# A change to a kernel

A Trainium2 kernel in raw Bass. Each change is traced through the code before it is run; then its result is given, and at the end why.

## The inputs

From the reference program:

~~~python
kernel_name = 'mk_vit_tower_cls_d1_tok_img256_r4_bac19c'
~~~

The reference program's inputs, by name, type and shape:

~~~text
x: float32 [8, 64, 128, 64]
cls_tok: float32 [1, 1, 64]
L0_tok_W: float32 [64, 1152]
L0_attn_WQ: float32 [64, 64]
L0_attn_WK: float32 [64, 64]
L0_attn_WV: float32 [64, 64]
L0_ffn_Wr: float32 [64, 8]
L0_ffn_br: float32 [8]
L0_ffn_W1: float32 [8, 64, 64]
L0_ffn_b1: float32 [8, 64]
L0_ffn_g1: float32 [8, 64]
L0_ffn_be1: float32 [8, 64]
L0_ffn_m1: float32 [8, 64]
L0_ffn_v1: float32 [8, 64]
L0_ffn_W2: float32 [8, 64, 64]
L0_ffn_b2: float32 [8, 64]
L0_ffn_g2: float32 [8, 64]
L0_ffn_be2: float32 [8, 64]
L0_ffn_m2: float32 [8, 64]
L0_ffn_v2: float32 [8, 64]
L0_ffn_Wo: float32 [8, 64, 64]
L0_ffn_bo: float32 [8, 64]
~~~

## The kernel

This version passes the check below. Parts that the changes do not touch are left out, as marked.

~~~python
from contextlib import ExitStack
import numpy as np
import concourse.bass as bass
from concourse import mybir
F32 = mybir.dt.float32
F32R = mybir.dt.float32r
ALU = mybir.AluOpType
ACT = mybir.ActivationFunctionType
AX = mybir.AxisListType.X
NB, C, T, V = 8, 64, 128, 64
D = 64
NTOK = 16
PATCH = 16
STEP = 8
S = V * NTOK
NT = S // 128
# ... lines 17 to 19 left out
NEXP, NPAIR = 8, 4
CH = 512
QG = 4
SCALE = 1.0 / np.sqrt(D)
EPS_SUM = 1e-9
EPS_LN = 1e-5
# ... lines 26 to 43 left out
def tower(nc, x, cls_tok, tok_W, WQ, WK, WV, Wr, br, W1, b1, g1, be1, m1, v1,
          W2, b2, g2, be2, m2, v2, Wo, bo, ident_in, dft_in, out):
    ctx = ExitStack()
    def sb(name, shape, dt=F32):
        return ctx.enter_context(nc.sbuf_tensor(name, shape, dt))
    def pb(name, shape, dt=F32):
        return ctx.enter_context(nc.psum_tensor(name, shape, dt))
    def sem(name):
        return ctx.enter_context(nc.semaphore(name))
    with ctx:
        XW = sb("XW", [128, NPAIR * (S + 128)])
        X1 = sb("X1", [128, 4096])
        X = [x_[:, 0:4096].rearrange("p (j r v) -> p j r v", j=16, r=4) for x_ in (XW, X1)]
        WB = XW[:, 0:4096].rearrange("p (e s) -> p e s", e=NEXP)
        Z = sb("Z", [128, S])
# ... lines 59 to 62 left out
        e32 = [sb(f"e32_{i}", [128, NT, D]) for i in range(2)]
# ... lines 64 to 70 stand in the diff
        PT = [sb(f"PT{g}", [128, 4 * (g + 1), CH]) for g in range(2)]
        UT = sb("UT", [128, CH])
        half_m = UT
# ... lines 74 to 80 stand in the diff
        Wef = sb("Wef", [128, 5, 2, D])
# ... lines 82 to 86 left out
        c0B = sb("c0B", [128, D])
# ... lines 88 to 91 left out
        v0B = sb("v0B", [128, D])
        w00 = sb("w00", [128, 1])
        W1f = sb("W1f", [128, NEXP * D])
        W2f = sb("W2f", [128, NPAIR, D])
# ... lines 96 to 102 stand in the diff
        bnr = sb("bnr", [10 * NPAIR, 128])
        bn_s = sb("bn_s", [128, 2, NPAIR])
        bn_c = sb("bn_c", [128, 2, NPAIR])
        s1, c1 = bn_s[:, 0, :], bn_c[:, 0, :]
        onesf = sb("onesf", [128, 128])
        wob = sb("wob", [128, NT + 1, D])
# ... lines 109 to 112 left out
        r0max = sb("r0max", [128, NB])
# ... lines 114 to 116 left out
        cst = sb("cst", [128, 16])
        gl9 = sb("gl9", [128, 9, NEXP])
        gw9 = sb("gw9", [128, 9, NEXP])
        gs9 = sb("gs9", [128, 3, 9])
        f64 = sb("f64", [64, 128])
        clsS = sb("clsS", [8, 16])
        h2c = sb("h2c", [8, D])
        ccx = sb("ccx", [8, D])
        e2c = sb("e2c", [8, D])
        e2cT = sb("e2cT", [64, 8])
        h1c = sb("h1c", [128, NPAIR, 8])
        t2c = sb("t2c", [64, NEXP, 8])
        yTc = sb("yTc", [64, 8])
        Oc = sb("Oc", [8, D])
        Hs = H[:, 2:8, :].rearrange("p b n -> p (b n)")
        dgs, s2B = Hs[:, 0:CH], Hs[:, CH:CH + NPAIR * D]
        EPs = EP[:, :, :].rearrange("p a n -> p (a n)")
        Wraw = EPs[0:64, 768:768 + NRI * C].rearrange("p (g c) -> p g c", c=C)
        WTe = EPs[:, 1920:1920 + 640].rearrange("p (d g) -> p d g", d=D)
        WTo = EPs[:, 2560:2560 + 512].rearrange("p (d g) -> p d g", d=D)
        prE = prod[:, :, :, :].rearrange("p a b c -> p (a b c)")[:, 0:640].rearrange("p (d g) -> p d g", d=D)
# ... lines 138 to 155 stand in the diff
            sem(n) for n in "ld_first ld_w ld_ffn ld_bn st_cls".split())
        ld_x = [sem(f"ld_x{q}") for q in range(2)]
        wt_copied, evn_mul, evn_sum, odd_mul, odd_sum = (
            sem(n) for n in "wt_copied evn_mul evn_sum odd_mul odd_sum".split())
        y_ready, z_done, zt_ready, h_done = (
# ... lines 161 to 163 left out
        e_done, sr_ready, sr_done, r0_done = (
# ... lines 165 to 167 left out
        s_ready, max_done, negm_done, exp_done, tri_done, p_done, pt_ready, pt_done = (
            sem(n) for n in "s_ready max_done negm_done exp_done tri_done p_done pt_ready pt_done".split())
        u_ready, u_done, o_ready, p0_arg, p0_exp, p0_done, tot_done, rinv_done = (
            sem(n) for n in "u_ready u_done o_ready p0_arg p0_exp p0_done tot_done rinv_done".split())
        a0_done, ot_done, pv_done, pvs_done, h2_done = (
# ... lines 173 to 180 stand in the diff
            sem(n) for n in "l1_ready h1_done l2_ready t_done".split())
        l3_ready, y_done, tr_ready, oa_done, o_done, hw_done = (
# ... lines 183 to 200 stand in the diff
            engine, = (steps for steps in once.values() if step in steps)
            return [0, *(place + 1 for place, name in enumerate(engine) if name == step)][max(n, 0)]
        def up_to_last(batches):
            return min(batches, NB) if isinstance(batches, int) else batches
        def at(value):
            return max(value, 0) if isinstance(value, int) else value
        def bc(ap, n):
            return ap.unsqueeze(2).to_broadcast([ap.shape[0], ap.shape[1], n])
        def bct(ap, n):
            return ap.unsqueeze(1).to_broadcast([ap.shape[0], n, ap.shape[1]])
# ... lines 211 to 216 left out
        NCH = 12
        def place(t):
            return 2 * (t % QG) + t // QG
        block = ctx.enter_context(nc.Block())
        @block.sync
        def _(sp):
# ... lines 223 to 238 left out
            for half in range(2):
                sp.dma_start(W1f[64 * half:64 * half + 64, :].rearrange("p (e h) -> p e h", e=NEXP),
                               W1.rearrange("e d h -> d e h")).then_inc(ld_ffn, 16)
            for half in range(2):
                sp.dma_start(W2f[64 * half:64 * half + 64, :, :],
# ... lines 244 to 250 stand in the diff
                load_x(2 * j, 0)
                load_x(2 * j + 1, 1)
            def store(k, b, c):
                sp.wait_ge(o_done, at(k + 2))
                dst = out[bass.ds(b, 1), 1 + CH * c:1 + CH * (c + 1), :].rearrange("a (t p) d -> p (a t) d", p=128)
# ... lines 256 to 265 left out
        def _(pool):
            pool.memset(half_m[:, :], -0.5).then_inc(pool_steps, 1)
            pool.memset(onesf[:, :], 1.0).then_inc(pool_steps, 1)
            pool.memset(cst[:, :], 1.0 / NB).then_inc(pool_steps, 1)
# ... lines 270 to 276 stand in the diff
                pool.wait_ge(odd_sum, at(r))
                pool.tensor_tensor(prO, WTo, bct(dft[:, r, 2 * EVEN:NRI], D), ALU.mult).then_inc(odd_mul, 1)
# ... lines 279 to 326 left out
            def ln2_rstd(b):
                pool.wait_ge(n2_ss, at(b + 1))
                pool.sem_inc(passed_pool)
                pool.tensor_scalar(st2[:, 2, :], st2[:, 1, :], 1.0 / D, EPS_LN, ALU.mult, ALU.add).then_inc(n2_var, 1)
# ... lines 331 to 343 stand in the diff
            pool.wait_ge(pool_steps, nth("const_set", 4))
            ln1_rstd(0)
            tri(0, 0)
            def body(b, q, first=False, last=False):
                for t in range(NT):
# ... lines 349 to 352 left out
                    if not first:
                        if t == 2:
                            add_rest(b - 1, 1)
# ... lines 356 to 383 stand in the diff
            pool.wait_ge(dve_steps, nth("q_wbc", 1))
            pool.tensor_tensor(h2c[:, :], h2c[:, :], wob[0:8, NT, :], ALU.add).then_inc(hw_done, 1)
# ... lines 386 to 389 left out
        def _(act):
            def copy(dst, src):
                return act.activation(dst, src, ACT.Copy)
# ... lines 393 to 454 left out
            def class_exp(b, g):
                act.wait_ge(p0_arg, at(2 * b + g + 1))
# ... lines 457 to 463 stand in the diff
                act.wait_ge(e2t_ready, at(b + 1))
                copy(E2T[:, bass.ds(b, 1), :], M1[:, :].unsqueeze(1)).then_inc(e2t_done, 1)
# ... lines 466 to 480 left out
            def body(b, q, first=False, last=False, y_next=True):
                for t in range(NT):
# ... lines 483 to 500 left out
                    if not first:
                        if t == 1:
                            class_exp(b - 1, 1)
# ... lines 504 to 514 stand in the diff
                body(2 * j + 2, 0)
            body(NB - 3, 1)
# ... lines 517 to 580 stand in the diff
            dve.wait_ge(ld_w, 64)
            dve.reduce_sum(st[:, 0, 0:1], c0B[:, :], AX).then_inc(dve_steps, 1)
# ... lines 583 to 661 left out
            def o_norm(b, g):
                dve.wait_ge(o_ready, at(2 * b + g + 1))
                dve.wait_ge(h2_done, at(2 * b + g))
                dve.tensor_tensor(ot[:, :, :], M1[:, 0:QG * D].rearrange("p (t d) -> p t d", d=D), bc(pz[:, 3, :], D),
                                  ALU.mult).then_inc(ot_done, 1)
            def ln2_centre(b):
                dve.wait_ge(h2_done, at(2 * b + 2))
                dve.sem_inc(passed_dve)
                dve.reduce_sum(st2[:, 0, :], Hb(b), AX).then_inc(n2_sum, 1)
                dve.wait_ge(n2_sum, at(b + 1))
                dve.tensor_scalar(st2[:, 0, :], st2[:, 0, :], -1.0 / D, None, ALU.mult).then_inc(n2_mean, 1)
                dve.wait_ge(n2_mean, at(b + 1))
                dve.tensor_tensor(xc2[:, :, :], Hb(b), bc(st2[:, 0, :], D), ALU.add).then_inc(n2_cent, 1)
            def ln2_ss(b):
                dve.wait_ge(n2_sq, at(b + 1))
                dve.reduce_sum(st2[:, 1, :], e232[:, :, :], AX).then_inc(n2_ss, 1)
            def ln2_e(b):
                dve.wait_ge(n2_rstd, at(b + 1))
                dve.tensor_tensor(e2tok, xc2[:, :, :].rearrange("p (c i) d -> p c i d", c=2),
                                  st2[:, 3, :].rearrange("p (c i) -> p c i", c=2).unsqueeze(3).to_broadcast([128, 2, QG, D]),
                                  ALU.mult).then_inc(e2_done, 1)
            ln1_centre(0)
            ln1_ss(0, 0)
# ... lines 685 to 692 stand in the diff
                        smax(b, q, t + 1)
                    elif not last:
# ... lines 695 to 720 left out
                    if t == 6:
# ... lines 722 to 727 stand in the diff
                body(2 * j + 2, 0)
            body(NB - 1, 1, last=True)
# ... lines 730 to 768 stand in the diff
            dve.tensor_tensor(gl9[:, :, :], gl9[:, :, :], bc(gs9[:, 0, :], NEXP), ALU.subtract).then_inc(dve_steps, 1)
            dve.wait_ge(act_steps, nth("q_exp", 1))
# ... lines 771 to 773 left out
            dve.wait_ge(dve_steps, nth("q_rc", 1))
            dve.tensor_tensor(gw9[:, :, :], gl9[:, :, :], bc(gs9[:, 2, :], NEXP), ALU.mult).then_inc(dve_steps, 1)
# ... lines 776 to 798 stand in the diff
                dve.wait_ge(hw_done, at(2 * b + c + 2))
                dve.wait_ge(st_half[c], at(16 * b))
                y = (M0, M1)[c][:, :].rearrange("p (t s d) -> p t s d", s=2, d=D)
# ... lines 802 to 823 stand in the diff
            out_add(NB - 1, 1)
        @block.tensor
        def _(pe):
            ON = dict(start=True, stop=True)
# ... lines 828 to 919 left out
            def o_group(b, g):
                pe.wait_ge(u_done, at(2 * b + g + 1))
                for i in range(QG):
                    rows = slice(0, D if g == 0 and i == 0 else 128)
                    ins = pe.matmul(M1[:, D * i:D * i + D], UT[rows, 128 * i:128 * i + 128], WVT[rows, :], **ON)
                ins.then_inc(o_ready, 1)
            def e2_turn(b):
                pe.wait_ge(e2_done, at(b + 1))
                for i in range(QG):
                    ins = pe.transpose(M1[:, 128 * i:128 * i + 128], e232[:, 2 * i:2 * i + 2, :], ident[:, :])
                ins.then_inc(e2t_ready, 1)
# ... lines 931 to 950 left out
            for c in range(2):
                for s in range(2):
                    rows = slice(64 * s, 64 * s + 64)
# ... lines 954 to 962 left out
# ... lines 963 to 974 stand in the diff
                        score(b, q, t + 2)
                    if not last:
# ... lines 977 to 997 left out
                    if t == 4:
                        u_group(b, q, 0)
# ... lines 1000 to 1005 stand in the diff
                body(2 * j + 2, 0)
            body(NB - 3, 1)
# ... lines 1008 to 1071 stand in the diff
                if j == 0:
                    pe.wait_ge(o_done, at(2 * b + 1))
                pe.wait_ge(t_done, at(8 * b + 2 * j + 2))
# ... lines 1075 to 1081 stand in the diff
                pe.wait_ge(y_done, at(2 * b + c + 1))
# ... lines 1083 to 1130 stand in the diff
            turn_out(NB - 1, 1)
# ... lines 1132 to 1155 left out
~~~

## The check

Each version is built for the chip and then run in the instruction-level simulator with its race detector on. The run must end, and the outputs must be finite and agree with the reference within bounds. A version can fail by a data race, a semaphore race, a deadlock, NaN or inf, wrong values, a read of memory that it has not written, or a refusal by the build. The simulator fills memory that was never written with NaN and refuses most reads of bytes that still belong to an earlier tile. The race detector takes semaphore waits and drains, with what follows from them, as order. Queue order serves between TensorE's matmuls and transposes, except in the row-tile case below; on another engine it does not order a compute instruction's write after an earlier compute instruction's read, whatever the distance. It also counts as data races, when nothing orders them, two engines on one PSUM bank and 32-partition quadrant, reads included; two matmuls from different row tiles of one tiling mode into one bank and quadrant; and two Pool instructions in which different Q7 cores both read or both write the same 16 partitions, the cores being counted from each operand's start partition. A wait on an engine's compute instruction covers its earlier compute instructions. Most reads of SBUF or PSUM bytes last written under another tensor's name are refused, padding included.

## Change 1, to the kernel above

~~~diff
--- before.py
+++ after.py
@@ -64,7 +64,7 @@
         prod = sb("prod", [128, NT, 2, D])
         xc2 = sb("xc2", [128, NT, D])
         e232 = sb("e232", [128, NT, D])
-        feat = sb("feat", [128, NT, D])
+        facc = sb("facc", [128, 1, CH])
         eT = [sb(f"eT{i}", [128, CH]) for i in range(2)]
         G = [sb(f"G{i}", [128, S]) for i in range(2)]
         EP = sb("EP", [128, 3, S])
@@ -74,7 +74,8 @@
         pv = sb("pv", [128, QG, D])
         ot = sb("ot", [128, QG, D])
         E2T = sb("E2T", [128, NB, CH])
-        h1 = sb("h1", [128, 2, NPAIR, CH])
+        h1 = [h_.rearrange("p (c a s) -> p c a s", c=2, a=NPAIR)
+              for h_ in (sb("h1", [128, 2 * NPAIR * CH])[:, :], X1[:, :])]
         t2b = sb("t2b", [128, NPAIR, CH])
         ident = sb("ident", [128, 128])
         dft = sb("dft", [128, 5, NRI])
@@ -96,7 +97,7 @@
         Wof = sb("Wof", [128, NEXP, D])
         c2sel = sb("c2sel", [64, NEXP * NEXP])
         negc2 = sb("negc2", [128, NEXP])
-        Wr_s = sb("Wr_s", [64, NEXP])
+        WrB = sb("WrB", [128, 2 * NEXP])
         bo_s = sb("bo_s", [NEXP, D])
         brB = sb("brB", [128, NEXP])
         bn = sb("bn", [128, 5, 2, NPAIR])
@@ -138,18 +139,17 @@
         prO = Z[:, 0:512].rearrange("p (d g) -> p d g", d=D)
         sumE = e232[:, 0:5, :]
         sumO = xc2[:, 0:5, :]
-        FT = Z[0:64, :]
         wT = EPs[0:NEXP, 0:9 * 128]
         gx = [EPs[:, 1152:2176].rearrange("p (t n) -> p t n", t=NT), prod[:, :, :, :].rearrange("p t s d -> p t (s d)")]
         e2tok = e232[:, :, :].rearrange("p (i c) d -> p c i d", c=2)
-        ftok = feat[:, :, :].rearrange("p (c i) d -> p c i d", c=2)
         O32 = [xc[:, QG * i:QG * i + QG, :] for i in range(2)]
-        t2 = [(EPs[:, CH * e:CH * e + CH] if e < 4 else t2b[:, e - 4, :]) for e in range(NEXP)]
+        t2 = [[PT[1][:, e, :] for e in range(NEXP)],
+              [(EPs[:, CH * e:CH * e + CH] if e < 4 else t2b[:, e - 4, :]) for e in range(NEXP)]]
         yT = [UT, Z[:, 0:CH]]
         Sp = [pb(f"Sp{i}", [128, 2 * CH]) for i in range(2)]
         PTp = [pb(f"PTp{i}", [128, CH]) for i in range(2)]
-        M0 = pb("M0", [128, CH])
-        M1 = pb("M1", [128, CH])
+        MM = pb("MM", [128, 2 * CH])
+        M0, M1 = MM[:, 0:CH], MM[:, CH:2 * CH]
         L1p = [[Sp[i][:, CH * c:CH * c + CH] for c in range(2)] for i in range(2)]
         L2p = [PTp[0], PTp[1]]
         ld_first, ld_w, ld_ffn, ld_bn, st_cls = (
@@ -173,8 +173,8 @@
             sem(n) for n in "a0_done ot_done pv_done pvs_done h2_done".split())
         n2_sum, n2_mean, n2_cent, n2_sq, n2_ss, n2_var, n2_rstd = (
             sem(n) for n in "n2_sum n2_mean n2_cent n2_sq n2_ss n2_var n2_rstd".split())
-        e2_done, feat_done, e2t_ready, e2t_done = (
-            sem(n) for n in "e2_done feat_done e2t_ready e2t_done".split())
+        e2_done, facc_done, e2t_ready, e2t_done = (
+            sem(n) for n in "e2_done facc_done e2t_ready e2t_done".split())
         passed_pool, passed_dve = (
             sem(n) for n in "passed_pool passed_dve".split())
         l1_ready, h1_done, l2_ready, t_done = (
@@ -183,18 +183,18 @@
             sem(n) for n in "l3_ready y_done tr_ready oa_done o_done hw_done".split())
         st_half = [sem(f"st_half{c}") for c in range(2)]
         once = {
-            "pool_steps": """const_set const_set const_set const_set ag_z c_var c_rstd bn_var bn_m bn_rstd bn_scale bn_ms bn_shift
+            "pool_steps": """const_set const_set const_set const_set ag_z wr_z c_var c_rstd bn_var bn_m bn_rstd bn_scale bn_ms bn_shift
                 bn_c2z bn_diag bn_w2
                 k_h1 k_h2 k_var k_rstd""".split(),
             "act_steps": """a_copied a_copied a_copied a_copied bn_Tc c_sq c_e0Tc c_vecc c_vecc c_ag c_ag
                 bn_row bn_neg bn_neg bn_c2 bn_c2
-                k_exp k_sq k_eTc q_fc q_fc q_cmc q_exp q_wTc q_wTc q_wTc q_bcc q_bcc q_bcc q_bcc
+                k_exp k_sq k_eTc q_cmc q_exp q_bcc q_bcc q_bcc q_bcc q_wTc q_wTc
                 c_h1 c_h1 c_h1 c_h1 c_y""".split(),
-            "dve_steps": """c_sum c_mean c_cent wef_done wef_done c_ss c_e0 c_w00p c_w00 bn_bo
+            "dve_steps": """c_sum c_mean c_cent wef_done wef_done c_ss c_e0 c_w00p c_w00
                 k_max k_max2 k_neg k_p0 k_tot k_rc k_a0 k_sum k_mean k_cent k_ss k_e2
-                q_lgb q_mx q_sub q_sum q_rc q_w q_gx q_gx q_gx q_gx q_wbc c_t""".split(),
-            "pe_steps": """wraw_T wraw_T wraw_T bn_T a_ready c_e0T c_vec bn_rows bn_c2wo k_r0T q_fT q_fT k_eT q_cm q_lg
-                q_wT q_wT q_wT q_bc q_bc q_bc q_bc q_wb c_l1 c_l2 c_l3 c_tr""".split(),
+                bn_bo q_lga q_lgb q_mx q_sub q_sum q_rc q_w q_gx q_gx q_gx q_gx q_wbc c_t""".split(),
+            "pe_steps": """wraw_T wraw_T wraw_T bn_T a_ready c_e0T c_vec bn_rows k_r0T k_eT q_lf q_lg
+                q_bc q_bc q_bc q_bc q_wT q_wb c_l1 c_l2 c_l3 c_tr""".split(),
         }
         pool_steps, act_steps, dve_steps, pe_steps = (sem(engine) for engine in once)
         def nth(step, n):
@@ -244,7 +244,9 @@
                                W2.rearrange("(a s) h k -> s h a k", s=2)[half, :, :, :]).then_inc(ld_ffn, 16)
             for half in range(2):
                 sp.dma_start(Wof[64 * half:64 * half + 64, :, :], Wo.rearrange("e h k -> h e k")).then_inc(ld_ffn, 16)
-            sp.dma_start(Wr_s[:, :], Wr).then_inc(ld_ffn, 16)
+            sp.wait_ge(pool_steps, nth("wr_z", 1))
+            for c in range(2):
+                sp.dma_start(WrB[64 * c:64 * c + 64, NEXP * c:NEXP * c + NEXP], Wr).then_inc(ld_ffn, 16)
             sp.dma_start(bo_s[:, :], bo).then_inc(ld_ffn, 16)
             sp.dma_start(brB[:, :], br.rearrange("(a e) -> a e", a=1).to_broadcast([128, NEXP])).then_inc(ld_ffn, 16)
             with sp.Fori(1, NB // 2) as j:
@@ -270,7 +272,8 @@
             pool.wait_ge(pool_steps, nth("const_set", 3))
             pool.memset(cst[:, 8:16], -0.5).then_inc(pool_steps, 1)
             pool.memset(agT[:, :], 0.0).then_inc(pool_steps, 1)
-            pool.memset(feat[:, :, :], 0.0).then_inc(feat_done, 1)
+            pool.memset(WrB[:, :], 0.0).then_inc(pool_steps, 1)
+            pool.memset(facc[:, :, :], 0.0).then_inc(facc_done, 1)
             pool.wait_ge(ld_first, 48)
             pool.wait_ge(wt_copied, 3)
             for r in range(5):
@@ -331,13 +334,13 @@
                 pool.wait_ge(n2_var, at(b + 1))
                 pool.sem_inc(passed_pool)
                 pool.tensor_tensor(st2[:, 3, :], st2[:, 2, :], cst[:, 8:8 + NT], ALU.pow).then_inc(n2_rstd, 1)
-            def ln2_feat(b):
-                pool.wait_ge(e2_done, at(b + 1))
+            def feat_sum(b):
+                pool.wait_ge(e2t_done, at(b + 1))
                 pool.sem_inc(passed_pool)
-                pool.wait_ge(feat_done, at(b + 1))
+                pool.wait_ge(facc_done, at(b + 1))
                 pool.sem_inc(passed_pool)
-                pool.tensor_tensor(ftok, ftok, e2tok, ALU.add).then_inc(feat_done, 1)
-            pool.wait_ge(ld_ffn, 16 * 9)
+                pool.tensor_tensor(facc[:, :, :], facc[:, :, :], E2T[:, bass.ds(b, 1), :], ALU.add).then_inc(facc_done, 1)
+            pool.wait_ge(ld_ffn, 16 * 10)
             pool.wait_ge(act_steps, nth("bn_row", 1))
             pool.tensor_tensor(W2f[:, :, :], W2f[:, :, :], s2B.rearrange("p (a n) -> p a n", a=NPAIR),
                                ALU.mult).then_inc(pool_steps, 1)
@@ -356,28 +359,32 @@
                         if t == 5:
                             ln2_rstd(b - 1)
                         if t == 7:
-                            ln2_feat(b - 1)
+                            feat_sum(b - 1)
                     if not last:
                         if t == 1:
                             ln1_rstd(b + 1)
                     if t == 6:
                         add_rest(b, 0)
+                    if t == 5 and last:
+                        class_h()
+            def class_h():
+                pool.wait_ge(dve_steps, nth("k_a0", 1))
+                pool.tensor_tensor(ccx[:, :], v0B[0:8, :], clsS[:, 6:7].to_broadcast([8, D]), ALU.mult).then_inc(pool_steps, 1)
+                pool.wait_ge(pool_steps, nth("k_h1", 1))
+                pool.tensor_tensor(h2c[:, :], ccx[:, :], c0B[0:8, :], ALU.add).then_inc(pool_steps, 1)
+            def class_rstd():
+                pool.wait_ge(dve_steps, nth("k_ss", 1))
+                pool.tensor_scalar(clsS[:, 10:11], clsS[:, 9:10], 1.0 / D, EPS_LN, ALU.mult, ALU.add).then_inc(pool_steps, 1)
+                pool.wait_ge(pool_steps, nth("k_var", 1))
+                pool.tensor_tensor(clsS[:, 11:12], clsS[:, 10:11], cst[0:8, 8:9], ALU.pow).then_inc(pool_steps, 1)
             body(0, 0, first=True)
             with pool.Fori(0, NB // 2 - 1) as j:
                 body(2 * j + 1, 1)
                 body(2 * j + 2, 0)
             body(NB - 1, 1, last=True)
+            class_rstd()
             add_rest(NB - 1, 1)
             ln2_rstd(NB - 1)
-            ln2_feat(NB - 1)
-            pool.wait_ge(dve_steps, nth("k_a0", 1))
-            pool.tensor_tensor(ccx[:, :], v0B[0:8, :], clsS[:, 6:7].to_broadcast([8, D]), ALU.mult).then_inc(pool_steps, 1)
-            pool.wait_ge(pool_steps, nth("k_h1", 1))
-            pool.tensor_tensor(h2c[:, :], ccx[:, :], c0B[0:8, :], ALU.add).then_inc(pool_steps, 1)
-            pool.wait_ge(dve_steps, nth("k_ss", 1))
-            pool.tensor_scalar(clsS[:, 10:11], clsS[:, 9:10], 1.0 / D, EPS_LN, ALU.mult, ALU.add).then_inc(pool_steps, 1)
-            pool.wait_ge(pool_steps, nth("k_var", 1))
-            pool.tensor_tensor(clsS[:, 11:12], clsS[:, 10:11], cst[0:8, 8:9], ALU.pow).then_inc(pool_steps, 1)
             def resid(b, c):
                 hb = Hb(b, QG * c, QG)
                 pool.tensor_tensor(hb, hb, wob[:, QG * c:QG * c + QG, :], ALU.add).then_inc(hw_done, 1)
@@ -457,7 +464,6 @@
                 act.activation(pz[:, 1, :], pz[:, 0, :], ACT.Exp).then_inc(p0_exp, 1)
             def ln2_sq(b):
                 act.wait_ge(n2_cent, at(b + 1))
-                act.wait_ge(feat_done, at(b + 1))
                 act.wait_ge(e2t_ready, at(b))
                 act.activation(e232[:, :, :], xc2[:, :, :], ACT.Square).then_inc(n2_sq, 1)
             def e2t_copy(b):
@@ -504,11 +510,23 @@
                             u_copy(b - 1, 1)
                         if t == 4:
                             ln2_sq(b - 1)
+                        if t == 7 and last:
+                            act.wait_ge(dve_steps, nth("k_cent", 1))
+                            act.activation(e2c[:, :], ccx[:, :], ACT.Square).then_inc(act_steps, 1)
                         if t == 7:
                             e2t_copy(b - 1)
                     if t == 5:
                         class_exp(b, 0)
                         u_copy(b, 0)
+                    if t == 3 and last:
+                        act.wait_ge(dve_steps, nth("k_neg", 1))
+                        act.activation(clsS[:, 3:4], clsS[:, 2:3], ACT.Exp).then_inc(act_steps, 1)
+            def h1_pair(b, p):
+                for c in range(2):
+                    act.wait_ge(l1_ready, at(8 * b + 2 * p + c + 1))
+                    act.wait_ge(l2_ready, at(8 * (b - 1) + 2 * p - 6))
+                    act.activation(h1[b % 2][:, c, p, :], L1p[p % 2][c], ACT.Relu, bias=c1[:, p:p + 1],
+                                   scale=s1[:, p:p + 1]).then_inc(h1_done, 1)
             body(0, 0, first=True)
             with act.Fori(0, NB // 2 - 2) as j:
                 body(2 * j + 1, 1)
@@ -517,64 +535,56 @@
             body(NB - 2, 0, y_next=False)
             body(NB - 1, 1, last=True, y_next=False)
             b = NB - 1
+            class_exp(b, 1)
             pt_copy(b, NT - 1)
+            h1_pair(0, 0)
+            h1_pair(0, 1)
             u_copy(b, 1)
-            class_exp(b, 1)
-            act.wait_ge(dve_steps, nth("k_neg", 1))
-            act.activation(clsS[:, 3:4], clsS[:, 2:3], ACT.Exp).then_inc(act_steps, 1)
+            h1_pair(0, 2)
+            h1_pair(0, 3)
+            h1_pair(1, 0)
             ln2_sq(b)
+            act.wait_ge(pe_steps, nth("k_eT", 1))
+            copy(e2cT[:, :], M0[0:64, 128:136]).then_inc(act_steps, 1)
+            copy(f64[:, :], M0[0:64, 144:272]).then_inc(act_steps, 1)
+            h1_pair(1, 1)
+            h1_pair(1, 2)
             e2t_copy(b)
-            act.wait_ge(dve_steps, nth("k_cent", 1))
-            act.activation(e2c[:, :], ccx[:, :], ACT.Square).then_inc(act_steps, 1)
-            act.wait_ge(pe_steps, nth("k_eT", 1))
-            copy(e2cT[:, :], M1[0:64, 0:8]).then_inc(act_steps, 1)
-            for c in range(2):
-                act.wait_ge(pe_steps, nth("q_fT", c + 1))
-                act.activation(FT[:, CH * c:CH * c + CH], Sp[0][0:64, CH * c:CH * c + CH], ACT.Copy, scale=1.0 / NB)\
-                    .then_inc(act_steps, 1)
-            act.wait_ge(pe_steps, nth("q_cm", 1))
-            copy(f64[:, :], Sp[1][0:64, CH:CH + 128]).then_inc(act_steps, 1)
+            h1_pair(1, 3)
             act.wait_ge(dve_steps, nth("q_sub", 1))
             act.activation(gl9[:, :, :], gl9[:, :, :], ACT.Exp).then_inc(act_steps, 1)
-            for c in range(3):
-                act.wait_ge(pe_steps, nth("q_wT", c + 1))
-                n = QG if c < 2 else 1
-                copy(wT[:, CH * c:CH * c + 128 * n], PTp[c % 2][0:8, 0:128 * n]).then_inc(act_steps, 1)
             for i in range(NPAIR):
                 act.wait_ge(pe_steps, nth("q_bc", i + 1))
-                copy(WB[:, 2 * i:2 * i + 2, :], Sp[i % 2][:, :].rearrange("p (e s) -> p e s", e=2)).then_inc(act_steps, 1)
-            def h1_pair(b, p):
-                for c in range(2):
-                    act.wait_ge(l1_ready, at(8 * b + 2 * p + c + 1))
-                    act.wait_ge(l2_ready, at(8 * b + 2 * p - 6))
-                    act.activation(h1[:, c, p, :], L1p[p % 2][c], ACT.Relu, bias=c1[:, p:p + 1],
-                                   scale=s1[:, p:p + 1]).then_inc(h1_done, 1)
+                copy(WB[:, 2 * i:2 * i + 2, :], (MM, Sp[0], MM, Sp[1])[i][:, :].rearrange("p (e s) -> p e s", e=2))\
+                    .then_inc(act_steps, 1)
+            act.wait_ge(pe_steps, nth("q_wT", 1))
+            copy(wT[:, 0:S], MM[0:8, :]).then_inc(act_steps, 1)
+            copy(wT[:, S:S + 128], Sp[0][0:8, 0:128]).then_inc(act_steps, 1)
             def y_copy(b, c):
                 act.wait_ge(l3_ready, at(4 * b + 4))
                 act.wait_ge(tr_ready, at(2 * b + c - 1))
                 copy(yT[c][:, :], (M0, M1)[c][:, :]).then_inc(y_done, 1)
             act.wait_ge(pe_steps, nth("c_l1", 1))
             for p in range(NPAIR):
-                act.activation(h1c[:, p, :], M1[:, 8 * p:8 * p + 8], ACT.Relu, bias=c1[:, p:p + 1],
+                act.activation(h1c[:, p, :], M1[:, 128 + 8 * p:136 + 8 * p], ACT.Relu, bias=c1[:, p:p + 1],
                                scale=s1[:, p:p + 1]).then_inc(act_steps, 1)
-            for p in range(NPAIR):
-                h1_pair(0, p)
+            h1_pair(2, 0)
+            h1_pair(2, 1)
             act.wait_ge(pe_steps, nth("c_l3", 1))
-            copy(yTc[:, :], M1[0:64, 32:40]).then_inc(act_steps, 1)
-            def h1_next(b):
-                for p in range(NPAIR):
-                    h1_pair(b + 1, p)
-            h1_next(0)
-            y_copy(0, 0)
-            y_copy(0, 1)
-            h1_next(1)
-            with act.Fori(2, NB - 1) as b:
+            copy(yTc[:, :], M1[0:64, 320:328]).then_inc(act_steps, 1)
+            h1_pair(2, 2)
+            h1_pair(2, 3)
+            for b in range(1, NB):
+                if b + 2 < NB:
+                    h1_pair(b + 2, 0)
+                    h1_pair(b + 2, 1)
                 y_copy(b - 1, 0)
                 y_copy(b - 1, 1)
-                h1_next(b)
-            for b in (NB - 2, NB - 1):
-                y_copy(b, 0)
-                y_copy(b, 1)
+                if b + 2 < NB:
+                    h1_pair(b + 2, 2)
+                    h1_pair(b + 2, 3)
+            y_copy(NB - 1, 0)
+            y_copy(NB - 1, 1)
         @block.vector
         def _(dve):
             dve.wait_ge(ld_first, 48)
@@ -685,8 +695,34 @@
             ln1_e(0, 0)
             ln1_sr(0, 0)
             smax(0, 0, 0)
-            dve.wait_ge(pe_steps, nth("bn_c2wo", 1))
-            dve.tensor_tensor(bo_s[:, :], PTp[1][0:NEXP, 0:D], bo_s[:, :], ALU.add).then_inc(dve_steps, 1)
+            def class_max():
+                dve.wait_ge(pe_steps, nth("k_r0T", 1))
+                dve.reduce_max(clsS[:, 0:1], M0[0:8, 0:128], AX).then_inc(dve_steps, 1)
+                dve.wait_ge(dve_steps, nth("k_max", 1))
+                dve.tensor_scalar(clsS[:, 1:2], clsS[:, 0:1], w00[0:8, 0:1], -SCALE, ALU.max, ALU.mult).then_inc(dve_steps, 1)
+                dve.wait_ge(dve_steps, nth("k_max2", 1))
+                dve.scalar_tensor_tensor(out=clsS[:, 2:3], in0=w00[0:8, 0:1], scalar=SCALE, in1=clsS[:, 1:2],
+                                         op0=ALU.mult, op1=ALU.add).then_inc(dve_steps, 1)
+            def class_weight():
+                dve.wait_ge(act_steps, nth("k_exp", 1))
+                dve.scalar_tensor_tensor(out=clsS[:, 4:5], in0=w00[0:8, 0:1], scalar=0.0, in1=clsS[:, 3:4],
+                                         op0=ALU.not_equal, op1=ALU.mult).then_inc(dve_steps, 1)
+                dve.wait_ge(dve_steps, nth("k_p0", 1))
+                dve.tensor_scalar(clsS[:, 5:6], clsS[:, 4:5], EPS_SUM, None, ALU.add).then_inc(dve_steps, 1)
+                dve.wait_ge(dve_steps, nth("k_tot", 1))
+                dve.reciprocal(clsS[:, 5:6], clsS[:, 5:6]).then_inc(dve_steps, 1)
+                dve.wait_ge(dve_steps, nth("k_rc", 1))
+                dve.tensor_tensor(clsS[:, 6:7], clsS[:, 4:5], clsS[:, 5:6], ALU.mult).then_inc(dve_steps, 1)
+            def class_centre():
+                dve.wait_ge(pool_steps, nth("k_h2", 1))
+                dve.reduce_sum(clsS[:, 7:8], h2c[:, :], AX).then_inc(dve_steps, 1)
+                dve.wait_ge(dve_steps, nth("k_sum", 1))
+                dve.tensor_scalar(clsS[:, 8:9], clsS[:, 7:8], -1.0 / D, None, ALU.mult).then_inc(dve_steps, 1)
+                dve.wait_ge(dve_steps, nth("k_mean", 1))
+                dve.tensor_scalar(ccx[:, :], h2c[:, :], clsS[:, 8:9], None, ALU.add).then_inc(dve_steps, 1)
+            def class_ss():
+                dve.wait_ge(act_steps, nth("k_sq", 1))
+                dve.reduce_sum(clsS[:, 9:10], e2c[:, :], AX).then_inc(dve_steps, 1)
             def body(b, q, first=False, last=False):
                 for t in range(NT):
                     if t < NT - 1:
@@ -722,6 +758,15 @@
                         o_norm(b, 0)
                     if t == 6 and not first:
                         ln2_e(b - 1)
+                    if last:
+                        if t == 2:
+                            class_max()
+                        if t == 4:
+                            class_weight()
+                        if t == 6:
+                            class_centre()
+                        if t == 7:
+                            class_ss()
             body(0, 0, first=True)
             with dve.Fori(0, NB // 2 - 1) as j:
                 body(2 * j + 1, 1)
@@ -730,39 +775,21 @@
             b = NB - 1
             class_arg(b, 1, 1)
             p0_rest(b, 1, 1)
-            o_norm(b, 1)
-            dve.wait_ge(pe_steps, nth("k_r0T", 1))
-            dve.reduce_max(clsS[:, 0:1], PTp[0][0:8, 0:128], AX).then_inc(dve_steps, 1)
-            dve.wait_ge(dve_steps, nth("k_max", 1))
-            dve.tensor_scalar(clsS[:, 1:2], clsS[:, 0:1], w00[0:8, 0:1], -SCALE, ALU.max, ALU.mult).then_inc(dve_steps, 1)
-            dve.wait_ge(dve_steps, nth("k_max2", 1))
-            dve.scalar_tensor_tensor(out=clsS[:, 2:3], in0=w00[0:8, 0:1], scalar=SCALE, in1=clsS[:, 1:2],
-                                     op0=ALU.mult, op1=ALU.add).then_inc(dve_steps, 1)
-            dve.wait_ge(act_steps, nth("k_exp", 1))
-            dve.scalar_tensor_tensor(out=clsS[:, 4:5], in0=w00[0:8, 0:1], scalar=0.0, in1=clsS[:, 3:4],
-                                     op0=ALU.not_equal, op1=ALU.mult).then_inc(dve_steps, 1)
-            dve.wait_ge(dve_steps, nth("k_p0", 1))
-            dve.tensor_scalar(clsS[:, 5:6], clsS[:, 4:5], EPS_SUM, None, ALU.add).then_inc(dve_steps, 1)
-            dve.wait_ge(dve_steps, nth("k_tot", 1))
-            dve.reciprocal(clsS[:, 5:6], clsS[:, 5:6]).then_inc(dve_steps, 1)
-            dve.wait_ge(dve_steps, nth("k_rc", 1))
-            dve.tensor_tensor(clsS[:, 6:7], clsS[:, 4:5], clsS[:, 5:6], ALU.mult).then_inc(dve_steps, 1)
-            ln2_centre(b)
-            ln2_ss(b)
-            ln2_e(b)
-            dve.wait_ge(pool_steps, nth("k_h2", 1))
-            dve.reduce_sum(clsS[:, 7:8], h2c[:, :], AX).then_inc(dve_steps, 1)
-            dve.wait_ge(dve_steps, nth("k_sum", 1))
-            dve.tensor_scalar(clsS[:, 8:9], clsS[:, 7:8], -1.0 / D, None, ALU.mult).then_inc(dve_steps, 1)
-            dve.wait_ge(dve_steps, nth("k_mean", 1))
-            dve.tensor_scalar(ccx[:, :], h2c[:, :], clsS[:, 8:9], None, ALU.add).then_inc(dve_steps, 1)
-            dve.wait_ge(act_steps, nth("k_sq", 1))
-            dve.reduce_sum(clsS[:, 9:10], e2c[:, :], AX).then_inc(dve_steps, 1)
             dve.wait_ge(pool_steps, nth("k_rstd", 1))
             dve.tensor_scalar(e2c[:, :], ccx[:, :], clsS[:, 11:12], None, ALU.mult).then_inc(dve_steps, 1)
+            o_norm(b, 1)
+            ln2_centre(b)
+            dve.wait_ge(pe_steps, nth("k_eT", 1))
+            dve.tensor_tensor(bo_s[:, :], M0[0:NEXP, 288:288 + D], bo_s[:, :], ALU.add).then_inc(dve_steps, 1)
+            ln2_ss(b)
+            dve.wait_ge(pe_steps, nth("q_lf", 1))
+            dve.scalar_tensor_tensor(out=gl9[:, :, :], in0=M0[:, 0:72].rearrange("p (t e) -> p t e", e=NEXP), scalar=1.0 / NB,
+                                     in1=bct(brB[:, :], 9), op0=ALU.mult, op1=ALU.add).then_inc(dve_steps, 1)
+            ln2_e(b)
             dve.wait_ge(pe_steps, nth("q_lg", 1))
-            dve.tensor_tensor(gl9[:, :, :], Sp[1][:, 0:72].rearrange("p (t e) -> p t e", e=NEXP), bct(brB[:, :], 9),
-                              ALU.add).then_inc(dve_steps, 1)
+            dve.wait_ge(dve_steps, nth("q_lga", 1))
+            dve.scalar_tensor_tensor(out=gl9[:, 0:NT, :], in0=M0[:, 0:64].rearrange("p (t e) -> p t e", e=NEXP),
+                                     scalar=1.0 / NB, in1=gl9[:, 0:NT, :], op0=ALU.mult, op1=ALU.add).then_inc(dve_steps, 1)
             dve.wait_ge(dve_steps, nth("q_lgb", 1))
             dve.reduce_max(gs9[:, 0, :], gl9[:, :, :], AX).then_inc(dve_steps, 1)
             dve.wait_ge(dve_steps, nth("q_mx", 1))
@@ -776,23 +803,15 @@
             dve.wait_ge(dve_steps, nth("q_w", 1))
             def spread(i):
                 for s in range(2):
-                    w_ = gw9[:, 0:NT, 2 * i + s].rearrange("p (c j) -> p j c", c=2).unsqueeze(3).to_broadcast([128, QG, 2, D])
+                    w_ = gw9[:, 0:NT, 2 * i + s].rearrange("p (j c) -> p j c", c=2).unsqueeze(3).to_broadcast([128, QG, 2, D])
                     ins = dve.tensor_copy(gx[i % 2][:, QG * s:QG * s + QG, :].rearrange("p j (c d) -> p j c d", c=2), w_)
                 ins.then_inc(dve_steps, 1)
-            spread(0)
-            spread(1)
-            for i in (2, 3):
-                dve.wait_ge(pe_steps, nth("q_bc", i - 1))
-                spread(i)
-            dve.wait_ge(pe_steps, nth("q_wb", 1))
-            dve.tensor_copy(wob[:, 0:NT, :], M1[:, :].rearrange("p (t d) -> p t d", d=D))
-            dve.tensor_copy(wob[:, NT, :], PTp[1][:, 128:128 + D]).then_inc(dve_steps, 1)
             def gated(b, p):
                 for s in range(2):
                     e = 2 * p + s
                     dve.wait_ge(l2_ready, at(8 * b + e + 1))
-                    dve.wait_ge(l3_ready, at(4 * b + p - 3))
-                    dve.scalar_tensor_tensor(out=t2[e], in0=L2p[s][:, :], scalar=negc2[:, e:e + 1], in1=WB[:, e, :],
+                    dve.wait_ge(l3_ready, at(4 * (b - 1) + p - 3))
+                    dve.scalar_tensor_tensor(out=t2[b % 2][e], in0=L2p[s][:, :], scalar=negc2[:, e:e + 1], in1=WB[:, e, :],
                                              op0=ALU.max, op1=ALU.mult).then_inc(t_done, 1)
             def out_add(b, c):
                 dve.wait_ge(tr_ready, at(2 * b + c + 1))
@@ -802,22 +821,36 @@
                 dve.tensor_tensor(O32[c][:, :, :], y[:, :, 0, :], Hb(b, QG * c, QG), ALU.add).then_inc(oa_done, 1)
                 dve.wait_ge(oa_done, at(2 * b + c + 1))
                 dve.tensor_tensor(O32[c][:, :, :], y[:, :, 1, :], O32[c][:, :, :], ALU.add).then_inc(o_done, 1)
+            spread(0)
+            spread(1)
+            dve.wait_ge(pe_steps, nth("q_bc", 1))
+            spread(2)
+            dve.wait_ge(act_steps, nth("q_bcc", 1))
+            gated(0, 0)
+            dve.wait_ge(pe_steps, nth("q_bc", 2))
+            spread(3)
+            dve.wait_ge(act_steps, nth("q_bcc", 2))
+            gated(0, 1)
+            dve.wait_ge(act_steps, nth("q_bcc", 3))
+            gated(0, 2)
+            dve.wait_ge(pe_steps, nth("q_wb", 1))
+            dve.tensor_copy(wob[:, 0:NT, :], M0[:, :].rearrange("p (t d) -> p t d", d=D))
+            dve.tensor_copy(wob[:, NT, :], M1[:, 0:D]).then_inc(dve_steps, 1)
             dve.wait_ge(act_steps, nth("q_bcc", 4))
+            gated(0, 3)
             dve.wait_ge(pe_steps, nth("c_l2", 1))
             for e in range(NEXP):
-                ins = dve.scalar_tensor_tensor(out=t2c[:, e, :], in0=(M0, PTp[1])[e % 2][0:64, 8 * (e // 2):8 * (e // 2) + 8],
+                ins = dve.scalar_tensor_tensor(out=t2c[:, e, :], in0=(M0[0:64, 8 * (e // 2):8 * (e // 2) + 8],
+                                                                      M1[0:64, 256 + 8 * (e // 2):264 + 8 * (e // 2)])[e % 2],
                                                scalar=negc2[0:64, e:e + 1], in1=gw9[0:64, NT, e:e + 1].to_broadcast([64, 8]),
                                                op0=ALU.max, op1=ALU.mult)
             ins.then_inc(dve_steps, 1)
             dve.wait_ge(pe_steps, nth("c_tr", 1))
             dve.wait_ge(hw_done, 1)
-            dve.tensor_tensor(Oc[:, :], M0[0:8, 0:D], h2c[:, :], ALU.add).then_inc(o_done, 1)
-            def gated_all(b):
+            dve.tensor_tensor(Oc[:, :], M0[0:8, 64:64 + D], h2c[:, :], ALU.add).then_inc(o_done, 1)
+            for b in range(1, NB):
                 for p in range(NPAIR):
                     gated(b, p)
-            gated_all(0)
-            with dve.Fori(1, NB) as b:
-                gated_all(b)
                 out_add(b - 1, 0)
                 out_add(b - 1, 1)
             out_add(NB - 1, 0)
@@ -963,12 +996,6 @@
             score(0, 0, 0)
             score(0, 0, 1)
             z_turn(1)
-            pe.wait_ge(ld_ffn, 16 * 9)
-            pe.wait_ge(act_steps, nth("bn_c2", 2))
-            for e in range(NEXP):
-                ins = pe.matmul(PTp[1][0:NEXP, 0:D], c2sel[:, NEXP * e:NEXP * e + NEXP], Wof[0:64, e, :],
-                                start=(e == 0), stop=(e == NEXP - 1))
-            ins.then_inc(pe_steps, 1)
             def body(b, q, first=False, last=False, y_next=True):
                 for t in range(NT):
                     if t < NT - 2:
@@ -1000,6 +1027,10 @@
                     if t == 7 and not first:
                         pe.wait_ge(ot_done, at(2 * b + 1))
                         e2_turn(b - 1)
+                    if t == 1 and last:
+                        pe.wait_ge(r0_done, at(NB))
+                        pe.wait_ge(h_done, at(NB))
+                        pe.transpose(M0[0:8, 0:128], r0max[:, :], ident[:, :]).then_inc(pe_steps, 1)
             body(0, 0, first=True)
             with pe.Fori(0, NB // 2 - 2) as j:
                 body(2 * j + 1, 1)
@@ -1008,64 +1039,30 @@
             body(NB - 2, 0, y_next=False)
             body(NB - 1, 1, last=True, y_next=False)
             b = NB - 1
-            pe.wait_ge(r0_done, at(NB))
-            pe.wait_ge(pt_done, at(NCH * b + NCH))
-            u_group(b, 1, 1)
-            pe.transpose(PTp[0][0:8, 0:128], r0max[:, :], ident[:, :]).then_inc(pe_steps, 1)
-            o_group(b, 1)
-            pe.wait_ge(ot_done, at(2 * NB))
-            e2_turn(b)
-            pe.wait_ge(feat_done, at(NB + 1))
-            for c in range(2):
-                for i in range(QG):
-                    t = QG * c + i
-                    ins = pe.transpose(Sp[0][0:64, 128 * t:128 * t + 128], feat[:, t, :], ident[:, :])
-                ins.then_inc(pe_steps, 1)
-            pe.wait_ge(dve_steps, nth("k_e2", 1))
-            pe.wait_ge(e2t_done, at(NB))
-            pe.transpose(M1[0:64, 0:8], e2c[:, :], ident[0:8, 0:8]).then_inc(pe_steps, 1)
-            pe.matmul(Sp[1][0:64, CH:CH + 128], e2c[:, :], cst[0:8, 0:1].to_broadcast([8, 128]), **ON).then_inc(pe_steps, 1)
-            pe.wait_ge(act_steps, nth("q_fc", 2))
-            for t in range(NT):
-                pe.matmul(Sp[1][:, NEXP * t:NEXP * t + NEXP], FT[:, 128 * t:128 * t + 128], Wr_s[:, :], **ON)
-            pe.wait_ge(act_steps, nth("q_cmc", 1))
-            pe.matmul(Sp[1][:, NEXP * NT:NEXP * NT + NEXP], f64[:, :], Wr_s[:, :], **ON).then_inc(pe_steps, 1)
-            pe.wait_ge(dve_steps, nth("q_w", 1))
-            pe.wait_ge(dve_steps, nth("k_max", 1))
-            for c in range(3):
-                if c == 2:
-                    pe.wait_ge(act_steps, nth("q_wTc", 1))
-                for i in range(QG if c < 2 else 1):
-                    ins = pe.transpose(PTp[c % 2][0:8, 128 * i:128 * i + 128], gw9[:, QG * c + i, :], ident[:, :])
-                ins.then_inc(pe_steps, 1)
-            pe.wait_ge(act_steps, nth("k_eTc", 1))
-            for i in range(NPAIR):
-                pe.wait_ge(dve_steps, nth("q_gx", i + 1))
-                pe.wait_ge(act_steps, nth("q_bcc", i - 1))
-                for t in range(NT):
-                    ins = pe.transpose(Sp[i % 2][:, 128 * t:128 * t + 128], gx[i % 2][:, t, :], ident[:, :])
-                ins.then_inc(pe_steps, 1)
-            pe.wait_ge(act_steps, nth("q_wTc", 3))
-            for t in range(NT + 1):
-                dst = M1[:, D * t:D * t + D] if t < NT else PTp[1][:, 128:128 + D]
-                ins = pe.matmul(dst, wT[:, 128 * t:128 * t + 128], bo_s[:, :], **ON)
-            ins.then_inc(pe_steps, 1)
-            pe.wait_ge(dve_steps, nth("q_wbc", 1))
-            pe.wait_ge(act_steps, nth("q_bcc", 4))
+            pe.wait_ge(ld_ffn, 16 * 10)
             pe.wait_ge(pool_steps, nth("bn_w2", 1))
             def layer1(b, p):
+                pe.wait_ge(e2t_done, at(b + 1))
                 for c in range(2):
                     rows = slice(64 * c, 64 * c + 64)
+                    if b == 0 and p < 2:
+                        pe.wait_ge(p_done, at(8 * NB - 1 + p))
+                    if b == 2 and p < 2:
+                        pe.wait_ge(act_steps, nth("q_bcc", 2 * p + 2))
+                    if b == 2 and p == 0:
+                        pe.wait_ge(act_steps, nth("q_wTc", 2))
                     pe.wait_ge(h1_done, at(8 * b + 2 * p + c - 3))
                     pe.matmul(L1p[p % 2][c], W1f[rows, 128 * p:128 * p + 128],
                               E2T[rows, b, :], **ON).then_inc(l1_ready, 1)
             def layer2(b, p):
+                if b == 0 and p == 0:
+                    pe.wait_ge(pt_done, at(NCH * NB))
                 pe.wait_ge(t_done, at(8 * b + 2 * p))
                 pe.wait_ge(h1_done, at(8 * b + 2 * p + 2))
                 for c in range(2):
                     for s in range(2):
                         rows = slice(64 * s, 64 * s + 64)
-                        ins = pe.matmul(L2p[s][64 * c:64 * c + 64, :], W2f[rows, p, :], h1[rows, c, p, :], **ON)
+                        ins = pe.matmul(L2p[s][64 * c:64 * c + 64, :], W2f[rows, p, :], h1[b % 2][rows, c, p, :], **ON)
                         if c == 1:
                             ins.then_inc(l2_ready, 1)
             def layer3(b, j):
@@ -1075,7 +1072,7 @@
                 for s in range(2):
                     for c in range(2):
                         rows = slice(64 * c, 64 * c + 64)
-                        ins = pe.matmul((M0, M1)[c][64 * s:64 * s + 64, :], Wof[rows, 2 * j + s, :], t2[2 * j + s][rows, :],
+                        ins = pe.matmul((M0, M1)[c][64 * s:64 * s + 64, :], Wof[rows, 2 * j + s, :], t2[b % 2][2 * j + s][rows, :],
                                         start=(j == 0), stop=(j == NPAIR - 1), skip_group_check=True)
                 ins.then_inc(l3_ready, 1)
             def turn_out(b, c):
@@ -1083,48 +1080,106 @@
                 for i in range(QG):
                     ins = pe.transpose((M0, M1)[c][:, 128 * i:128 * i + 128], yT[c][:, 128 * i:128 * i + 128], ident[:, :])
                 ins.then_inc(tr_ready, 1)
-            for p in range(NPAIR):
-                ins = pe.matmul(M1[:, 8 * p:8 * p + 8], W1f[0:64, 128 * p:128 * p + 128], e2cT[:, :], **ON)
-            ins.then_inc(pe_steps, 1)
+            def weight_rows(i):
+                pe.wait_ge(dve_steps, nth("q_gx", i + 1))
+                if i == 1:
+                    pe.wait_ge(h1_done, 14)
+                if i == 2:
+                    pe.wait_ge(act_steps, nth("q_bcc", 1))
+                if i == 3:
+                    pe.wait_ge(h1_done, 16)
+                for t in range(NT):
+                    ins = pe.transpose((MM, Sp[0], MM, Sp[1])[i][:, 128 * t:128 * t + 128], gx[i % 2][:, t, :], ident[:, :])
+                ins.then_inc(pe_steps, 1)
             layer1(0, 0)
             layer1(0, 1)
+            u_group(b, 1, 1)
+            layer1(0, 2)
+            o_group(b, 1)
+            layer1(0, 3)
+            pe.wait_ge(dve_steps, nth("k_max", 1))
+            pe.wait_ge(dve_steps, nth("k_e2", 1))
+            pe.wait_ge(act_steps, nth("bn_c2", 2))
+            for e in range(NEXP):
+                pe.matmul(M0[0:NEXP, 288:288 + D], c2sel[:, NEXP * e:NEXP * e + NEXP], Wof[0:64, e, :],
+                          start=(e == 0), stop=(e == NEXP - 1))
+            pe.transpose(M0[0:64, 128:136], e2c[:, :], ident[0:8, 0:8])
+            pe.matmul(M0[0:64, 144:272], e2c[:, :], onesf[0:8, 0:128], **ON).then_inc(pe_steps, 1)
+            layer1(1, 0)
+            layer1(1, 1)
+            pe.wait_ge(facc_done, NB)
+            pe.wait_ge(act_steps, nth("q_cmc", 1))
+            pe.wait_ge(dve_steps, nth("bn_bo", 1))
+            for i in range(QG):
+                pe.matmul(M0[:, 16 * i:16 * i + 16], facc[:, 0, 128 * i:128 * i + 128], WrB[:, :], **ON)
+            pe.matmul(M0[:, 64:72], f64[:, :], WrB[0:64, 0:NEXP], **ON).then_inc(pe_steps, 1)
+            layer1(1, 2)
+            pe.wait_ge(ot_done, at(2 * NB))
+            e2_turn(b)
+            pe.wait_ge(e2t_done, at(NB))
+            pe.wait_ge(dve_steps, nth("q_lga", 1))
+            for i in range(QG):
+                ins = pe.matmul(M0[:, 16 * i:16 * i + 16], E2T[:, b, 128 * i:128 * i + 128], WrB[:, :], **ON)
+            ins.then_inc(pe_steps, 1)
+            layer1(1, 3)
+            layer2(0, 0)
+            pe.wait_ge(dve_steps, nth("q_w", 1))
+            weight_rows(0)
+            weight_rows(1)
+            weight_rows(2)
+            layer2(0, 1)
+            weight_rows(3)
+            pe.wait_ge(act_steps, nth("q_bcc", 3))
+            for t in range(NT):
+                pe.transpose(MM[0:8, 128 * t:128 * t + 128], gw9[:, place(t), :], ident[:, :])
+            pe.transpose(Sp[0][0:8, 0:128], gw9[:, NT, :], ident[:, :]).then_inc(pe_steps, 1)
+            layer2(0, 2)
+            pe.wait_ge(act_steps, nth("q_wTc", 2))
+            for t in range(NT + 1):
+                ins = pe.matmul(MM[:, D * t:D * t + D], wT[:, 128 * t:128 * t + 128], bo_s[:, :], **ON)
+            ins.then_inc(pe_steps, 1)
+            layer1(2, 0)
+            layer1(2, 1)
+            pe.wait_ge(dve_steps, nth("q_wbc", 1))
+            for p in range(NPAIR):
+                ins = pe.matmul(M1[:, 128 + 8 * p:136 + 8 * p], W1f[0:64, 128 * p:128 * p + 128], e2cT[:, :], **ON)
+            ins.then_inc(pe_steps, 1)
+            layer2(0, 3)
             for p in range(NPAIR):
                 pe.wait_ge(act_steps, nth("c_h1", p + 1))
                 for s in range(2):
                     rows = slice(64 * s, 64 * s + 64)
-                    ins = pe.matmul((M0, PTp[1])[s][0:64, 8 * p:8 * p + 8], W2f[rows, p, :], h1c[rows, p, :], **ON)
+                    dst = (M0[0:64, 8 * p:8 * p + 8], M1[0:64, 256 + 8 * p:264 + 8 * p])[s]
+                    ins = pe.matmul(dst, W2f[rows, p, :], h1c[rows, p, :], **ON)
             ins.then_inc(pe_steps, 1)
-            layer1(0, 2)
+            layer1(2, 2)
             pe.wait_ge(dve_steps, nth("c_t", 1))
             for e in range(NEXP):
-                ins = pe.matmul(M1[0:64, 32:40], Wof[0:64, e, :], t2c[:, e, :], start=(e == 0), stop=(e == NEXP - 1),
+                ins = pe.matmul(M1[0:64, 320:328], Wof[0:64, e, :], t2c[:, e, :], start=(e == 0), stop=(e == NEXP - 1),
                                 skip_group_check=True)
             ins.then_inc(pe_steps, 1)
-            layer1(0, 3)
+            layer1(2, 3)
             pe.wait_ge(act_steps, nth("c_y", 1))
-            pe.transpose(M0[0:8, 0:64], yTc[:, :], ident[0:64, 0:64]).then_inc(pe_steps, 1)
-            def block(b, prev=True, nxt=True):
+            pe.transpose(M0[0:8, 64:128], yTc[:, :], ident[0:64, 0:64]).then_inc(pe_steps, 1)
+            def block(b, nxt=True):
                 layer2(b, 0)
-                if prev:
-                    layer3(b - 1, 0)
-                    layer3(b - 1, 1)
+                layer3(b - 1, 0)
+                layer3(b - 1, 1)
                 layer2(b, 1)
-                if prev:
-                    layer3(b - 1, 2)
-                    layer3(b - 1, 3)
+                layer3(b - 1, 2)
+                layer3(b - 1, 3)
                 layer2(b, 2)
                 if nxt:
-                    layer1(b + 1, 0)
-                    layer1(b + 1, 1)
+                    layer1(b + 2, 0)
+                    layer1(b + 2, 1)
                 layer2(b, 3)
-                if prev:
-                    turn_out(b - 1, 0)
-                    turn_out(b - 1, 1)
+                turn_out(b - 1, 0)
+                turn_out(b - 1, 1)
                 if nxt:
-                    layer1(b + 1, 2)
-                    layer1(b + 1, 3)
-            for b in range(NB):
-                block(b, prev=b > 0, nxt=b < NB - 1)
+                    layer1(b + 2, 2)
+                    layer1(b + 2, 3)
+            for b in range(1, NB):
+                block(b, nxt=b < NB - 2)
             for j in range(NPAIR):
                 layer3(NB - 1, j)
             turn_out(NB - 1, 0)
~~~

### Trace

1. Hunks in order.
   - `feat` becomes `facc` [128,1,CH].
   - `h1` becomes two views, the second over `X1`.
   - `Wr_s` becomes `WrB` [128,16].
   - `FT` and `ftok` go, and `t2` gains a second set in `PT[1]`.
   - `M0` and `M1` become the halves of `MM`.
   - `feat_done` becomes `facc_done`.
   - The `once` lists change: `wr_z` is added, `bn_bo` moves, `q_lga` and `q_lf` are added, and `q_wT` and `q_wTc` shrink.
   - sync loads `WrB` twice.
   - Pool zeroes `WrB` and `facc`, and gets `feat_sum`, `class_h` and `class_rstd`.
   - ACT starts `h1_pair` early and interleaves the gating copies.
   - DVE moves the class work into the last body, moves `bn_bo` after `k_eT`, and splits the logits in two.
   - PE moves `bn_c2wo` into `M0`, adds `weight_rows`, and runs layer 1 two batches ahead.

2. Spaces. `facc` is 512 floats per partition, as `feat` was. `h1` stays at 4096 floats and `X1` has 4096 = 2·4·512, so the rearrange fits. `WrB` adds 8 floats. PSUM holds Sp 4 banks, PTp 2 and MM 2, eight in all; each half of MM is one 2 KiB bank, so single matmuls stay in a bank.

3. Does the load count agree? W1f 2, W2f 2, Wof 2, WrB 2, bo 1 and br 1 make 10, and the printed waits became `16 * 10`. The WrB load follows `nth("wr_z", 1)`, place 6 in the pool list; the memsets before it are const_set ×4 and ag_z. That agrees.

4. Is `facc` complete? The memset gives `facc_done` 1, and `feat_sum(b - 1)` at t == 7 runs for batches 0 to 6, giving 8. PE waits `facc_done, NB`, which is 8. Batch 7 is added by a second matmul group from `E2T[:, b, ...]`.

   The layout: E2T has partition c·64+d and column 128i+p. With block-diagonal `WrB`, column 16i+8c+e results, so `gl9` slot is 2i+c. `spread` uses "(j c)", and the wT transposes use `place(t)` = 2(t%4)+t//4. These are consistent. The class row now sums with `onesf`, and 1/NB is applied in the DVE instruction, so the scale holds.

5. Is the double buffering of h1 and t2 right? `h1_pair(b, p)` waits l2_ready 8(b-1)+2p-6. Layer2(b-2,p) ends at 8(b-2)+2p+2, the same number. `gated` waits l3_ready 4(b-1)+p-3, and layer3(b-2,p) ends at 4(b-2)+p+1, the same. For b=2, p=0 these are 2 and 1. Layer 1's wait 8b+2p+c-3 is the h1_done of pair p-2; for b=1, p=0 it is 5 for c=0, i.e. h1(0,2,0). Correct.

   `PT[1]` is overwritten by `gated(0, ...)` after l2_ready ≥ 1, and that layer 2 follows `u_group(b, 1, 1)` on PE, whose wait covers it.

6. Does the class chain in the last body deadlock? PE t=1 transposes r0max. DVE t=2 gives k_max to k_neg, ACT t=3 does k_exp, DVE t=4 reaches k_a0, Pool t=5 does k_h2, DVE t=6 gives k_cent, and ACT t=7 does k_sq. DVE t=7 gives k_ss and Pool then gives k_rstd. No printed backward edge exists. The waits inside `u_group` and the h step are left out and stay unjudged.

7. Tail order. PE's `layer1(0, 2)` needs h1_done 1, which ACT's `h1_pair(0, 0)` gives before `u_copy(b, 1)`. `o_group` follows. `k_e2` comes from DVE before `o_norm(b, 1)`. PE then writes `M0[0:NEXP, 288:288 + D]`, `M0[0:64, 128:136]` and `M0[0:64, 144:272]`, with one increment, k_eT. No cycle appears.

8. Who reads that bank after k_eT? ACT runs `act.wait_ge(pe_steps, nth("k_eT", 1))`, then `copy(e2cT[:, :], M0[0:64, 128:136])` and `copy(f64[:, :], M0[0:64, 144:272])`. DVE runs `dve.wait_ge(pe_steps, nth("k_eT", 1))`, then `dve.tensor_tensor(bo_s[:, :], M0[0:NEXP, 288:288 + D], ...)`. All are in bank M0; ACT covers partitions 0 to 63 and DVE 0 to 7, so quadrant 0 is shared. The Trainium skill's PSUM page states that ScalarE and VectorE on one bank and quadrant collide, reads against reads and disjoint columns included.

9. Does any wait order the two sides?
   - Before its copies ACT runs `ln2_sq(b)`, which waits `n2_cent`. DVE raises that in `ln2_centre(b)`, before its bo_s add, so it does not cover the add.
   - In the other direction DVE's only wait between `ln2_centre` and the add is k_eT, a PE step. PE had no wait on ACT's copies by then.
   - `q_cmc` (ACT's copies) and `bn_bo` (DVE's add) are joined only at PE, before q_lf, which is after both.
   - DVE's `ln2_ss` waits `n2_sq`, which ACT raises before the copies.
   
   No chain orders either pair of accesses. Before the change the three results went to M1, Sp[1] and PTp[1], so this meeting is new.

10. Later places. DVE's q_lga read follows q_lf, and PE's second logit group waits q_lga. `weight_rows(0)` waits q_gx 1, which follows DVE's q_lgb. `weight_rows(2)` waits q_bcc 1, and the wT transposes wait q_bcc 3. `yTc` reads M1 after c_l3, while `t2c` was read before c_t. These close.

11. Weighing. Counts, layouts and ring distances hold, and no printed deadlock comes before the tail. The unordered ACT copies and DVE add on bank M0, quadrant 0 do not depend on timing for a detector that goes by waits. The forecast is a PSUM bank race there.

Verdict before the run: it fails with a data race (chance of passing: 5 in 100).

### Result

The version failed with a data race.

~~~text
PsumBankConflict: PSUM bank conflict (core 0): Activation READ(MM) and the earlier DVE READ(MM) both use PSUM bank 6, partitions 0-31, and nothing orders them: the earlier instruction is DVE instruction #419 and engine Activation is only synchronized with DVE instructions through #418.
Prior Instruction I-2160 : DVE TensorTensor wait:S[pe_steps]>=10 out=[dt.float32@bo_s_set:[[64, 8], [1, 64]]] in=[dt.float32@MM_set+288:[[1024, 8], [1, 64]], dt.float32@bo_s_set:[[64, 8], [1, 64]]] op=AluOpType.add  update:S[dve_steps]++1
Current Instruction I-1267 : ACT Activation wait:S[pe_steps]>=10 out=[dt.float32@e2cT_set:[[8, 64], [1, 8]]] in=[dt.float32@MM_set+128:[[1024, 64], [1, 8]], 0, 1, 0] func=ActivationFunctionType.Copy  update:S[act_steps]++1
~~~

## Trying a fix

Steps 8 and 9 found it: DVE #419 is the `bo_s` add, the ACT read of `MM` the `e2cT` copy, bank 6. DVE must wait for `q_cmc`. Same slip in M1: after `c_h1` 1, PE writes columns 256 on while ACT reads the next pair; wait for all four.

~~~diff
--- before.py
+++ after.py
@@ -781,4 +781,5 @@
             ln2_centre(b)
             dve.wait_ge(pe_steps, nth("k_eT", 1))
+            dve.wait_ge(act_steps, nth("q_cmc", 1))
             dve.tensor_tensor(bo_s[:, :], M0[0:NEXP, 288:288 + D], bo_s[:, :], ALU.add).then_inc(dve_steps, 1)
             ln2_ss(b)
@@ -1147,5 +1148,5 @@
             layer2(0, 3)
             for p in range(NPAIR):
-                pe.wait_ge(act_steps, nth("c_h1", p + 1))
+                pe.wait_ge(act_steps, nth("c_h1", NPAIR))
                 for s in range(2):
                     rows = slice(64 * s, 64 * s + 64)
~~~

`q_cmc` follows both ACT copies, whose only DVE need, `n2_cent`, comes before the add, so no cycle forms. `c_h1` 4 follows the last ACT read of `M1`, and those reads need only `c_l1`, which PE raises earlier. The remaining risk is a later conflict that the first stop hid, or one against left-out lines; the printed counts for `h1`, `t2` and `MM` close, so a pass is likely. Chance of passing: 82 in 100.

The patched version passed the check.

The run confirms that the patched version passes; it was not run on a chip. The wait on `q_cmc` cures the reported conflict, giving up overlap of DVE's `bo_s` add with ACT's two copies. "DVE must wait" is too strong: ACT waiting for `bn_bo` would also order them. `n2_cent` is not the copies' "only DVE need": through `k_eT` they also need DVE's `k_max` and `k_e2`, which come before the add too, so still no cycle forms. The `c_h1` hunk gives up overlap of the class layer 2 with ACT's later reads; no run tested it alone.

## Why change 1 failed

ACT's copies of `e2cT` and `f64` and DVE's `bo_s` add all read bank `M0` in quadrant 0 after `k_eT`, and nothing orders the two engines. The check counts that as a race, reads included; the Trainium skill's PSUM page names such a meeting of two reads as a collision. On the chip, such reads that overlap in time give a `PSUM_COLLISION` error and mostly wrong data. Before the change separate banks kept these accesses apart, and the class layer 2 wrote `M0` and `PTp[1]` while ACT read `M1`.

The trace in hindsight. The forecast was right. Steps 8 and 9 decided it.

Step 10 is false at "`t2c` was read before c_t": there DVE writes `t2c`, reading `M0` and `M1`; PE reads `t2c` after `c_t`. Step 10's list of later places also passes over the `c_h1` loop, where PE's writes into `M1` meet ACT's later reads of it; the patched version orders them.

Step 6 left waits in `u_group` and the h step unjudged because those lines are left out. The pass of the patched version shows that nothing else in these changes fails the check; it settles nothing about the chip.

To carry over. When a change packs several results into one PSUM bank, list every engine that reads or writes that bank and check that each pair sharing a quadrant from different engines is ordered by waits, directly or through another engine; a shared wait on the producer does not order two readers on different engines.
